# A change to a kernel

A Trainium2 kernel in raw Bass. Each change is traced through the code before it is run; then its result is given, and at the end why.

## The inputs

From the reference program:

~~~python
kernel_name = 'mk_seq_postln_d2_jaxref_r8_50f977'
~~~

The reference program's inputs, by name, type and shape:

~~~text
L0_attn_x: float32 [8, 512, 128]
L0_attn_Wq: float32 [128, 128]
L0_attn_Wm: float32 [128, 128]
L0_attn_W1: float32 [128, 256]
L0_attn_W2: float32 [256, 128]
L0_attn_g1: float32 [128]
L0_attn_b1: float32 [128]
L0_attn_g2: float32 [128]
L0_attn_b2: float32 [128]
L0_ffn_router_w: float32 [64, 128]
L0_ffn_w_gate: float32 [64, 128, 96]
L0_ffn_w_up: float32 [64, 128, 96]
L0_ffn_w_down: float32 [64, 96, 128]
L0_ffn_ws_gate_up: float32 [128, 192]
L0_ffn_ws_down: float32 [96, 128]
L1_attn_ln_w: float32 [128]
L1_attn_ln_b: float32 [128]
L1_attn_Wh: float32 [128, 512]
L1_attn_bh: float32 [512]
L1_attn_Wqk: float32 [128, 128]
L1_attn_bqk: float32 [128]
L1_attn_qk_w: float32 [4, 128]
L1_attn_qk_b: float32 [4, 128]
L1_attn_rel_table: float32 [32]
L1_attn_Wout: float32 [256, 128]
L1_attn_bout: float32 [128]
L1_ffn_Wg: float32 [8, 128]
L1_ffn_W1: float32 [8, 512, 128]
L1_ffn_b1: float32 [8, 512]
L1_ffn_Wo: float32 [128, 256]
L1_ffn_bo: float32 [128]
~~~

## The kernel

This version passes the check below. Parts that the changes do not touch are left out, as marked.

~~~python
import numpy as np
import concourse.bass as bass
from concourse import mybir
from contextlib import ExitStack
F32 = mybir.dt.float32
F32R = mybir.dt.float32r
I32 = mybir.dt.int32
U32 = mybir.dt.uint32
ALU = mybir.AluOpType
ACT = mybir.ActivationFunctionType
AX = mybir.AxisListType
P = 128
B, L, D = 8, 512, 128
T = B * L
NT = L // P
PAIRS = B // 2
EPS = 1e-5
H0, DH = 8, 16
ATTN_EPS = 1e-6
E0, K0N, F0, CAP = 64, 8, 96, 64
EP = E0 // 2
EP_EARLY = 12
AHEAD = 8
ROW = D + E0
NKEY = T * K0N
NEG = -3.0e38
STRUCK = 3.0e38
G, HID, QK = 32, 256, 128
BIAS_SCALE = float(QK) ** 0.5
NBUCKET, MAXDIST = 32, 128
E1, H1 = 8, 256
MASKED = -1e30
NROWS = 5 + 4 + 4 + E1 + 4 * E1
AT = dict(zT=0, accT=(10, 1), out=(11, 2), gate=2, y4=(11, 3), quads=3, gate2=3, v=4, outb=(15, 5), sim=6, off=7, atd=7, av=8, w=9, x3=10, x3T=12, lg=13, y=7, z=11)
GATING = {13: (1, 2, 3, 4), 14: (5, 6, 7, 8), 15: (9, 10, 11)}
GATE_STEPS = 11
def bcast_last(ap, n):
    shape = list(ap.shape) + [n]
    return ap.unsqueeze(len(shape) - 1).broadcast_to(shape)
def bcast_mid(ap, n):
    return ap.unsqueeze(1).broadcast_to([ap.shape[0], n, ap.shape[1]])
def bucket_runs():
    exact = NBUCKET // 2
    runs = []
    for n in range(G):
        if n < exact:
            b = n
        else:
            b = exact + int(np.float32(np.log(np.float32(n) / np.float32(exact))) / np.float32(np.log(MAXDIST / exact))
                            * np.float32(NBUCKET - exact))
            b = min(b, NBUCKET - 1)
        if runs and runs[-1][2] == b:
            runs[-1] = (runs[-1][0], runs[-1][1] + 1, b)
        else:
            runs.append((n, 1, b))
    return runs
def first(f):
    return isinstance(f, int) and f == 0
class StageA:
    N = B
    N_WEIGHTS = 10
    def __init__(self, sb, sem, where):
        self.b = b = {}
        def k(name, shape, dt=F32):
            b[name] = sb("a_" + name, shape, dt, where=where)
# ... lines 66 to 85 left out
    def seq(n):
        return n // 2 + PAIRS * (n % 2)
    def stored(self, eng):
        for u in range(2):
            eng.wait_ge(self.xw_stored[u], 32 * PAIRS)
    def consts(self, pool):
        g, b, s, nc = self.nc.gpsimd, self.b, self.s, self.nc
        c = [0]
        def chain(ins):
            c[0] += 1
            ins.then_inc(s["consts"], 1)
            pool.wait_ge(s["consts"], c[0])
# ... lines 98 to 101 left out
        hi = b["headmask"][:, D:D + H0]
        chain(g.affine_select(out=hm, in_=hm, compare_op=ALU.is_ge, fill=0.0, base=0, pattern=[[-DH, H0], [0, DH]], channel_multiplier=1))
        chain(g.affine_select(out=hm, in_=hm, compare_op=ALU.is_ge, fill=0.0, base=DH - 1, pattern=[[DH, H0], [0, DH]], channel_multiplier=-1))
        chain(g.affine_select(out=hi, in_=hi, compare_op=ALU.is_ge, fill=0.0, base=0, pattern=[[-DH, H0]], channel_multiplier=1))
        chain(g.affine_select(out=hi, in_=hi, compare_op=ALU.is_ge, fill=0.0, base=DH - 1, pattern=[[DH, H0]], channel_multiplier=-1))
        g.memset(b["eps"][:, :], EPS)
        chain(g.memset(b["mhalf"][:, :], -0.5))
# ... lines 109 to 111 left out
        chain(g.memset(b["tri"][:, :], -1.0))
        chain(g.affine_select(out=b["tri"][:, :], in_=b["tri"][:, :], compare_op=ALU.is_ge, fill=0.0, base=0, pattern=[[1, P]], channel_multiplier=-1))
        chain(g.memset(b["tri"][0:E0, E0:P], 0.0))
        chain(g.tensor_copy(b["tri_r"][:, :], b["tri"][:, :]))
        g.iota(b["tok"][:, :], pattern=[[-K0N, L]], base=0, channel_multiplier=0, allow_small_or_imprecise_dtypes=True)
        chain(g.memset(b["one"][:, :], 1.0))
        g.tensor_copy(b["tok_r"][:, :], b["tok"][:, :])
        chain(g.tensor_copy(b["one_r"][:, :], b["one"][:, :]))
        for u in range(2):
            ins = g.iota(b["offs"][u * E0:(u + 1) * E0, :], pattern=[[-K0N * L, PAIRS]], base=NKEY + 1 - K0N * L * PAIRS * u, channel_multiplier=0,
                         allow_small_or_imprecise_dtypes=True)
        chain(ins)
        self.consts_all = c[0]
    def sync_weights(self, sp, i):
        b, s = self.b, self.s
        self.load(sp, 0)
        sp.dma_start(b["Wq"][:, :], i["Wq"]).then_inc(self.x_loaded[0], 16)
        smalls = [(b["Wm"][:, :], i["Wm"]), (b["W1"][:, :], i["W1"]), (b["rw"][:, :], i["router_w"]),
                  (b["W2"][:, :, :], i["W2"].rearrange("(h p) d -> p h d", p=P)),
                  (b["g1"][:, :], i["g1"].partition_broadcast(P)), (b["g2"][:, :], i["g2"].partition_broadcast(P)),
                  (b["b12"][:, 0, :], i["b1"].partition_broadcast(P)), (b["b12"][:, 1, :], i["b2"].partition_broadcast(P))] + i["shared"]
        assert len(smalls) == self.N_WEIGHTS
        for dst, src in smalls:
            sp.dma_start(dst, src).then_inc(s["weights"], 16)
        self.load(sp, 1)
    def wait_x(self, eng, n):
        with_wq = 16 if n % 2 == 0 else 0
        eng.wait_ge(self.x_loaded[n % 2], 16 * (n // 2 + 1) + with_wq)
    def load(self, sp, n):
        u = n % 2
        if n >= 2:
            sp.wait_ge(self.s["xT_mm"], n - 1)
            sp.wait_ge(self.s["r_step"], n - 1)
        sp.dma_start(self.b[f"x{u}"][:, :].rearrange("p (j d) -> p j d", d=D), self.x_view[self.seq(n)]).then_inc(self.x_loaded[u], 16)
    def store(self, sp, n):
        u, at = n % 2, self.seq(n)
        xw = self.b[f"xw{u}"]
        sp.wait_ge(self.s["x1_sb"], n + 1)
        sp.wait_ge(self.s["w_sb"], n + 1)
        sp.dma_start(self.table_view[at], xw[:, :, :]).then_inc(self.xw_stored[u], 16)
        sp.dma_start(self.base_rows[:, at], xw[:, :, 0:D]).then_inc(self.xw_stored[u], 16)
# ... lines 153 to 188 left out
    def act(self, act):
        a, b, s, bank = self.nc.scalar, self.b, self.s, self.bank
        def setup_transposed():
            act.wait_ge(s["setup_pe"], 1)
            a.copy(b["WmT"][:, :], bank[4][:, 0:D]).then_inc(s["setup_act"], 1)
            act.wait_ge(s["setup_pe"], 2)
            a.copy(b["rwT"][:, :], bank[5][:, 0:E0]).then_inc(s["setup_act"], 1)
        def setup_folded():
            act.wait_ge(s["setup_pe"], 3)
            a.copy(b["WmW1"][:, :], bank[4][:, 2 * D:4 * D]).then_inc(s["setup_act"], 1)
        def copy_xT(n):
            act.wait_ge(s["xT_mm"], n + 1)
            if n:
                act.wait_ge(s["q_mm"], n)
            a.copy(b["xT"][:, :], bank[1][:, :]).then_inc(s["xT_sb"], 1)
        copy_xT(0)
        for k in range(self.N + 3):
# ... lines 206 to 261 left out
            n = k - 3
            if 0 <= n < self.N and n % 2:
                act.wait_ge(s["maskT_mm"], n // 2 + 1)
                if n > 1:
# ... lines 266 to 285 left out
    def dve(self, dve):
        v, b, s, bank, pair = self.nc.vector, self.b, self.s, self.bank, self.pair
# ... lines 288 to 301 left out
        for k in range(self.N + 3):
# ... lines 303 to 374 left out
            if n < self.N:
# ... lines 376 to 387 left out
                ins.then_inc(s["msg_sb"], 1)
            if 0 <= m < self.N and m % 2:
                i = m // 2
                if i == 0:
# ... lines 392 to 407 left out
    def pe(self, pe):
        t, b, s, bank, pair, ident = self.nc.tensor, self.b, self.s, self.bank, self.pair, self.ident
        def transposes(dst, src):
            for j in range(NT):
                ins = t.transpose(dst[:, j * P:(j + 1) * P], src(j), ident[:, :])
            return ins
        def tile(name):
            return lambda j: b[name][:, j * D:(j + 1) * D]
        def x_transpose(n):
            self.wait_x(pe, n)
            transposes(bank[1], tile(f"x{n % 2}")).then_inc(s["xT_mm"], 1)
        def setup_transposes():
            pe.wait_ge(s["weights"], 16 * self.N_WEIGHTS)
            t.transpose(bank[4][:, 0:D], b["Wm"][:, :], ident[:, :]).then_inc(s["setup_pe"], 1)
            t.transpose(bank[5][:, 0:E0], b["rw"][:, :], ident[0:E0, 0:E0]).then_inc(s["setup_pe"], 1)
        def setup_fold():
            pe.wait_ge(s["setup_act"], 1)
            t.matmul(bank[4][:, 2 * D:4 * D], b["WmT"][:, :], b["W1"][:, :], start=True, stop=True).then_inc(s["setup_pe"], 1)
        pe.wait_ge(self.ident_ready, 1)
        x_transpose(0)
        for k in range(self.N + 3):
            n = k
            if n < self.N:
                pe.wait_ge(s["xT_sb"], n + 1)
                if n >= 2:
                    pe.wait_ge(s["sqm_sb"], n - 1)
                if n >= 5 and n % 2:
                    pe.wait_ge(s["key_sb"], (n - 3) // 2)
                for j in range(NT):
                    ins = t.matmul(bank[2][:, j * D:(j + 1) * D], b["xT"][:, j * P:(j + 1) * P], b["Wq"][:, :], start=True, stop=True)
                ins.then_inc(s["q_mm"], 1)
                if n == 0:
                    setup_transposes()
            n = k - 1
            if 0 <= n < self.N:
# ... lines 443 to 448 left out
                for h in range(2):
                    t.matmul(bank[5 + h][:, :], b["WmW1"][:, h * D:(h + 1) * D], b["msgT"][:, :], start=True, stop=True).then_inc(s["hT_mm"], 1)
                if n:
                    pe.wait_ge(s["add"], 2 * n - 1)
                for j in range(NT):
                    ins = t.matmul(bank[3][:, j * D:(j + 1) * D], b["msgT"][:, j * P:(j + 1) * P], b["Wmg"][:, :], start=True, stop=True)
                if k < self.N:
                    pe.wait_ge(s["feat_sb"], k + 1)
                    pe.wait_ge(s["q_sb"], k + 1)
                for j in range(NT):
                    ins = t.matmul(bank[2][:, j * D:(j + 1) * D], b["msgT"][:, j * P:(j + 1) * P], b["Wmc"][:, :], start=True, stop=True)
                ins.then_inc(s["m2_mm"], 1)
            n = k
# ... lines 462 to 483 left out
            m = k - 3
            if 0 <= m < self.N and m % 2:
                pe.wait_ge(s["mask_sb"], m + 1)
                if k < self.N:
# ... lines 488 to 490 left out
            if n < self.N:
                pe.wait_ge(s["featT_sb"], n + 1)
                pe.wait_ge(s["kvs_sb"], n + 1)
                for j in range(NT):
                    w = D + H0
                    ins = t.matmul(pair[3][:, j // 2, (j % 2) * w:(j % 2 + 1) * w], b["featT"][:, j * P:(j + 1) * P], b["kvs"][:, :], start=True, stop=True)
                ins.then_inc(s["num_mm"], 1)
            n = k - 2
# ... lines 499 to 501 left out
            if k + 1 < self.N:
                if 0 <= m and m % 2:
                    pe.wait_ge(s["maskT_sb"], m // 2 + 1)
                x_transpose(k + 1)
            if 0 <= m < self.N and m % 2:
                pe.wait_ge(s["maskT_sb"], m // 2 + 1)
                if k - 1 < self.N:
                    pe.wait_ge(s["sqm_sb"], k)
                if m == 1:
                    pe.wait_ge(s["consts"], self.consts_all)
                t.matmul(bank[2][:, :], b["one_r"][:, :], b["tok_r"][:, :], start=True, stop=False)
                t.matmul(bank[2][:, :], b["tri_r"][:, :], b["maskT"][:, :], start=False, stop=True).then_inc(s["rank_mm"], 1)
            if 0 <= n < self.N:
                at = self.seq(n)
# ... lines 516 to 522 left out
                for j in range(NT):
                    ins = t.matmul(bank[5][:, j * E0:(j + 1) * E0], self.x1T_all[:, at * L + j * P:at * L + (j + 1) * P], b["rwT"][:, :], start=True, stop=True)
                ins.then_inc(s["lgt_mm"], 1)
            n = k
# ... lines 527 to 531 left out
class StageC:
    def __init__(self, nc, sb, sem):
        self.nc = nc
        keep = {}
        def k(name, shape, dt=F32):
            keep[name] = sb("c_" + name, shape, dt)
        k("rows", [NROWS, D]); k("cols", [P, NROWS]); k("whqk", [P, 2 * HID + QK])
        k("wh_hi", [P, 2 * HID + QK], F32R); k("wh_lo", [P, 2 * HID + QK], F32R)
        k("bias_row", [1, 2 * HID + QK]); k("last", [1, P]); k("shift", [P, P])
        k("quadw", [P, 2]); k("quadb", [P, 2])
# ... lines 542 to 558 left out
        def k(name, shape, dt=F32):
            b[name] = sb("c_" + name, shape, dt)
# ... lines 561 to 598 left out
        for dst, src in loads:
            sp.dma_start(dst, src).then_inc(self.setup_loaded, 16)
    def setup_sync_skew(self, sp):
        k, G2 = self.k, 2 * G - 1
        sp.wait_ge(self.setup_pool, self.pool_ext)
        sp.dma_start(self.skew.unsqueeze(0), k["ext"][0:1, 0:G2].unsqueeze(1).broadcast_to([1, G, G2])).then_inc(self.setup_skew, 16)
        sp.wait_ge(self.setup_skew, 16)
        sp.wait_ge(self.setup_pool, self.pool_masked)
        src = bass.AP(tensor=self.skew.tensor, offset=G - 1, ap=[[G2 - 1, G], [1, G]])
        for q in range(P // G):
            sp.dma_start(k["biasT"][q * G:(q + 1) * G, q * G:(q + 1) * G], src).then_inc(self.setup_skew, 16)
    def setup_pool_early(self, pool):
        g, k = self.nc.gpsimd, self.k
        c = [0]
        def chain(ins):
            c[0] += 1
            ins.then_inc(self.setup_pool, 1)
            pool.wait_ge(self.setup_pool, c[0])
# ... lines 617 to 634 left out
        chain(g.tensor_copy(k["shift"][:, :], self.ident[:, :]))
        chain(g.affine_select(out=k["shift"][:, 0:P - 1], in_=k["shift"][:, 0:P - 1], compare_op=ALU.not_equal, fill=-1.0, base=1 - P,
                              pattern=[[0, P - 1]], channel_multiplier=1))
        chain(g.tensor_scalar(k["wg8c"][:, :], k["wg8"][:, :], k["wg8"][:, D - 1:D], None, ALU.subtract))
# ... lines 639 to 641 left out
    def setup_pool_w1(self, pool):
        g, k, chain = self.nc.gpsimd, self.k, self.pool_chain
        pool.wait_ge(self.w1_loaded, 16)
        chain(g.tensor_copy(k["w127"][:, :], k["w1n"][:, :, D - 1]))
        for q in range(4):
            c = slice(8 * q, 8 * q + 8)
            ins = g.tensor_tensor(k["w1n"][:, c, 0:D - 1], k["w1n"][:, c, 0:D - 1], bcast_last(k["w127"][:, c], D - 1), ALU.subtract)
        chain(ins)
    def setup_pool_scale(self, pool):
        g, k, chain = self.nc.gpsimd, self.k, self.pool_chain
        cols = k["cols"]
        pool.wait_ge(self.act_setup, 1)
        g.tensor_scalar(k["shift"][:, 0:P - 1], k["shift"][:, 0:P - 1], cols[:, 0:1], None, ALU.mult)
        chain(g.tensor_copy(k["shift"][:, P - 1:P], cols[:, 1:2]))
        self.pool_shift = self.pool_c[0]
        pool.wait_ge(self.act_setup, 2)
        chain(g.tensor_copy(k["wh_hi"][:, :], k["whqk"][:, :]))
        chain(g.tensor_copy(k["w1n"][:, :, D - 1], cols[:, 21:53]))
        self.pool_w1 = self.pool_c[0]
    def setup_pool_late(self, pool):
        g, k, chain = self.nc.gpsimd, self.k, self.pool_chain
        cols = k["cols"]
        chain(g.tensor_tensor(k["wh_lo"][:, :], k["whqk"][:, :], k["wh_hi"][:, :].bitcast(F32), ALU.subtract))
        g.tensor_scalar(k["quadw"][:, :], cols[:, 5:7], 1.0 / G, None, ALU.mult)
        g.tensor_scalar(k["quadb"][:, :], cols[:, 9:11], 1.0 / G, None, ALU.mult)
        chain(g.tensor_copy(k["wg_hi"][:, :], k["wgT"][:, :]))
        chain(g.tensor_tensor(k["wg_lo"][:, :], k["wgT"][:, :], k["wg_hi"][:, :].bitcast(F32), ALU.subtract))
        pool.wait_ge(self.setup_skew, 16 * (1 + P // G))
        chain(g.affine_select(out=k["biasT"][:, :], in_=k["biasT"][:, :], compare_op=ALU.is_ge, fill=MASKED, base=0,
                              pattern=[[1, P]], channel_multiplier=-1))
        self.pool_done = self.pool_c[0]
    def setup_pe(self, pe):
        t, k, bank = self.nc.tensor, self.k, self.bank
# ... lines 675 to 682 left out
        for dst, c in ((bank[7][:, 0:2 * HID], slice(0, 2 * HID)), (bank[3][:, 384:384 + QK], slice(2 * HID, 2 * HID + QK))):
            t.matmul(dst, k["shift"][:, :], k["whqk"][:, c], start=True, stop=False)
            ins = t.matmul(dst, k["last"][:, :], k["bias_row"][:, c], start=False, stop=True)
        ins.then_inc(self.setup_cols, 1)
    def setup_act(self, act):
        a, k, bank = self.nc.scalar, self.k, self.bank
        act.wait_ge(self.setup_cols, 1)
        a.copy(k["cols"][:, :], bank[3][:, 0:NROWS])
        a.copy(k["wgT"][:, :], bank[3][:, 64:64 + E1])
        a.copy(k["woT"][:, :, :], bank[3][:, 128:128 + 2 * D].rearrange("p (h d) -> p h d", h=2)).then_inc(self.act_setup, 1)
        act.wait_ge(self.setup_cols, 2)
        a.copy(k["whqk"][:, 0:2 * HID], bank[7][:, 0:2 * HID])
        a.copy(k["whqk"][:, 2 * HID:], bank[3][:, 384:384 + QK]).then_inc(self.act_setup, 1)
    @staticmethod
    def bodies(eng, body):
        body(eng, 0, 1, r=0)
        body(eng, 1, 0, r=1, a=0)
        body(eng, 0, 1, r=2, a=1, f=0)
        with eng.Fori(0, (B - 4) // 2) as i:
            k = 2 * i
            body(eng, 1, 0, r=k + 3, a=k + 2, f=k + 1, t=k)
            body(eng, 0, 1, r=k + 4, a=k + 3, f=k + 2, t=k + 1)
        body(eng, 1, 0, r=B - 1, a=B - 2, f=B - 3, t=B - 4)
        body(eng, 0, 1, a=B - 1, f=B - 2, t=B - 3)
        body(eng, 1, 0, f=B - 1, t=B - 2)
        body(eng, 0, 1, t=B - 1)
    def sync(self, sp):
# ... lines 710 to 713 left out
        def body(sp, ur, ua, r=None, a=None, f=None, t=None):
            if r is not None and not (isinstance(r, int) and r == B - 1):
                if first(r):
                    sp.wait_ge(s["y"], 1)
                else:
# ... lines 719 to 729 left out
    def load_contrib(self, sp, r):
        src = self.contrib_view[r] if isinstance(r, int) else self.contrib_view[bass.ds(r, 1)].rearrange("o p j d -> (o p) j d")
        sp.dma_start(self.b["c"][:, :, :], src).then_inc(self.contrib_loaded, 16)
    def store_out(self, sp, f, u, half):
        dst = self.out_view[f] if isinstance(f, int) else self.out_view[bass.ds(f, 1)].rearrange("o p j d -> (o p) j d")
        src = self.b[f"outb{u}"][:, :].rearrange("p (j d) -> p j d", d=D)
        j = slice(2 * half, 2 * half + 2)
        sp.dma_start(dst[:, j, :], src[:, j, :]).then_inc(self.out_stored[u], 16)
    def pool(self, pool):
        g, b, s, k = self.nc.gpsimd, self.b, self.s, self.k
        def rstd(name, n, step, at, done, j=slice(0, NT)):
            var = b["mv_" + name][:, :].rearrange("p (j t) -> p j t", t=2)[:, j, 1]
            rs = b["rs_" + name][:, j]
            pool.wait_ge(s["mv_" + name], n)
            g.tensor_tensor(rs, var, k["eps"][:, j], ALU.add).then_inc(s[step], 1)
            pool.wait_ge(s[step], at)
            g.tensor_tensor(rs, rs, k["mhalf"][:, j], ALU.pow).then_inc(s[done], 1)
        def rstd_f(t, half):
            n = 2 * t + (half + 1)
            rstd("f", n, "rf_step", n, "rs_f", slice(2 * half, 2 * half + 2))
        def add_experts(f, uf, *which):
            for i in which:
                half, e = i // 7, i % 7 + 1
                pool.wait_ge(s["g"], 16 * f + (8 * half + e + 1))
                if e >= 2:
                    pool.wait_ge(s["acc"], 14 * f + i)
                acc = b[f"acc{uf}"][:, 2 * half:2 * half + 2, :]
                g.tensor_tensor(acc, acc, b["g"][:, (2 * uf + i) % 4, :, :], ALU.add).then_inc(s["acc"], 1)
# ... lines 758 to 764 left out
        def body(pool, ur, ua, r=None, a=None, f=None, t=None):
            c = b["c"]
            uf = ur
            summed = r is None or first(r)
            if not summed:
                pool.wait_ge(self.contrib_loaded, 16 * r)
# ... lines 771 to 818 left out
    def act(self, act):
        a_, b, s, k, bank = self.nc.scalar, self.b, self.s, self.k, self.bank
        cols, SIG = k["cols"], ACT.Sigmoid
        X, Y, Z = bank[5], bank[6], bank[7]
# ... lines 823 to 825 left out
        act.wait_ge(s["pad"], 2)
        def gate(a, step, src):
            if step >= 2:
                act.wait_ge(s["prod5"], 5 * a + (step - 1))
            a_.activation(b[f"sgt{step % 2}"][:, :], src[:, :], SIG).then_inc(s["sig5"], 1)
        def sig(f, q):
            act.wait_ge(s["u_mm"], 16 * f + (q + 1))
            if q >= 2 or not first(f):
                act.wait_ge(s["g"], 16 * f + (q - 1))
            a_.activation(b[f"sg{q % 2}"][:, :, :], self.pair[q % 2][:, :, H1:2 * H1], SIG).then_inc(s["sig"], 1)
        def body(act, ur, ua, r=None, a=None, f=None, t=None):
            uf = ur
            for q in range(2 * E1):
                if f is not None:
                    sig(f, q)
                if a is not None and q == AT["gate"]:
                    act.wait_ge(s["gate_mm"], 3 * a + 1)
                    gate(a, 0, X)
                for n, half in ((f, 0), (t, 1)):
                    if n is not None and q == AT["accT"][half]:
                        act.wait_ge(s["accT_mm"], 2 * n + (half + 1))
                        a_.copy(b["accT"][:, :], bank[4][:, :]).then_inc(s["accT"], 1)
                if a is not None:
                    if q == AT["zT"]:
                        act.wait_ge(s["zT_mm"], a + 1)
                        a_.copy(b["zh"][0:P - 1, :], X[0:P - 1, :]).then_inc(s["zh"], 1)
                    if q == AT["gate"]:
                        act.wait_ge(s["gate_mm"], 3 * a + 2)
                        gate(a, 1, Z)
                    if q == AT["v"]:
                        act.wait_ge(s["v_mm"], 2 * a + 1)
                        gate(a, 3, Z)
                        act.wait_ge(s["v_mm"], 2 * a + 2)
                        gate(a, 4, Y)
                    if q == AT["quads"]:
                        act.wait_ge(s["prod5"], 5 * a + 2)
# ... lines 862 to 865 left out
                    if q == AT["gate2"]:
                        act.wait_ge(s["gate_mm"], 3 * a + 3)
                        gate(a, 2, X)
                    if q == AT["sim"]:
                        act.wait_ge(s["off_mm"], 2 * a + 1)
# ... lines 871 to 881 left out
                    if q == AT["lg"]:
                        act.wait_ge(s["gate_step"], GATE_STEPS * a + 2)
                        a_.activation(b["s1"][:, :], b["dif"][:, :], SIG)
                        a_.activation(b["s2"][:, :], b["dif"][:, :], SIG, scale=-1.0).then_inc(s["sig_d"], 1)
                if r is not None and q == AT["z"]:
                    act.wait_ge(s["rz_step"], 9 * r + 5)
                    for j in range(NT):
# ... lines 889 to 892 left out
    def dve(self, dve):
        v, b, s, k, bank = self.nc.vector, self.b, self.s, self.k, self.bank
        cols = k["cols"]
        X, Y, Z = bank[5], bank[6], bank[7]
        def stats(name, src, n, tiles=range(NT)):
            st = b["st_" + name][:, :].rearrange("p (j t) -> p j t", t=6)
            mv = b["mv_" + name][:, :].rearrange("p (j t) -> p j t", t=2)
            for j in tiles:
                ins = v.bn_stats(st[:, j, :], src[:, j * D:(j + 1) * D])
            ins.then_inc(s["st_" + name], 1)
            dve.wait_ge(s["st_" + name], n)
            v.memset(self.landing(), 0.0)
            for j in tiles:
                ins = v.bn_aggr(mv[:, j, :], st[:, j, :])
            ins.then_inc(s["mv_" + name], 1)
        dve.wait_ge(self.rows_scattered, 16 * EP)
        def w1_low(q):
            dve.wait_ge(s["w1_hi"], q + 1)
            v.tensor_tensor(b["w1_lo"][:, q, :], bank[q % 4][:, :], b["w1_hi"][:, q, :].bitcast(F32), ALU.subtract).then_inc(s["w1_lo"], 1)
# ... lines 912 to 935 left out
        def norm(name, dst, src, rs, done, tiles=range(NT)):
            mv = b["mv_" + name][:, :].rearrange("p (j t) -> p j t", t=2)
            for j in tiles:
                ins = v.tensor_scalar(dst[:, j * D:(j + 1) * D], src[:, j * D:(j + 1) * D], mv[:, j, 0:1], rs[:, j:j + 1], ALU.subtract, ALU.mult)
            if done is not None:
                ins.then_inc(done, 1)
        def prod(a, step, src, dst):
            dve.wait_ge(s["sig5"], 5 * a + (step + 1))
            v.tensor_tensor(dst, src[:, :], b[f"sgt{step % 2}"][:, :], ALU.mult).then_inc(s["prod5"], 1)
        def unit(f, uf, q):
            half, e = divmod(q, E1)
            i = 7 * half + e - 1
            dve.wait_ge(s["sig"], 16 * f + (q + 1))
            if e and (i >= 4 or not first(f)):
                dve.wait_ge(s["acc"], 14 * f + (i - 3))
            for x in range(2):
                j = 2 * half + x
                dst = b["g"][:, (2 * uf + i) % 4, x, :] if e else b[f"acc{uf}"][:, j, :]
                ins = v.scalar_tensor_tensor(out=dst, in0=self.pair[q % 2][:, x, 0:H1], scalar=b[f"comb{uf}"][:, j * E1 + e:j * E1 + e + 1],
                                             in1=b[f"sg{q % 2}"][:, x, :], op0=ALU.mult, op1=ALU.mult)
            ins.then_inc(s["g"], 1)
# ... lines 957 to 976 left out
        def half_norm(t, ut, half):
            dve.wait_ge(s["rs_f"], 2 * t + (half + 1))
            dve.wait_ge(self.out_stored[ut], 16 * (t - ut) + 16)
            norm("f", b[f"outb{ut}"], bank[4], b["rs_f"], s["outb"], range(2 * half, 2 * half + 2))
        def gating(a, ua, step):
            def t3(ap):
                return ap.rearrange("p (j e) -> p j e", e=E1)
# ... lines 984 to 1019 left out
        def body(dve, ur, ua, r=None, a=None, f=None, t=None):
            uf = ur
            for q in range(2 * E1):
                if f is not None:
                    if q == 0:
                        dve.wait_ge(s["gate_step"], GATE_STEPS * f + GATE_STEPS)
                    unit(f, uf, q)
                if a is not None and q == AT["x3"]:
                    dve.wait_ge(s["rs_a"], a + 1)
                    norm("a", b[f"x3{ua}"], X, b["rs_a"], s["x3"])
                if t is not None and q == AT["y4"][1]:
                    half_sum(t, ua, 1)
                if t is not None and q == AT["outb"][1]:
                    half_norm(t, ua, 1)
                if f is not None and q == AT["y4"][0]:
                    half_sum(f, uf, 0)
                if a is not None:
                    if q == AT["zT"]:
                        dve.wait_ge(s["zh"], a + 1)
                        v.tensor_tensor(b["zl"][0:P - 1, :], X[0:P - 1, :], b["zh"][0:P - 1, :].bitcast(F32), ALU.subtract).then_inc(s["zl"], 1)
                    if q == AT["gate"]:
                        prod(a, 0, X, b["gateT"][:, 0, :])
                        prod(a, 1, Z, b["qkT"][:, :])
# ... lines 1043 to 1047 left out
                    if q == AT["sim"]:
                        dve.wait_ge(s["diag_mm"], a + 1)
                        t_, ml = b["t"][:, :, :], Y[:, :].rearrange("p (j i) -> p j i", i=P)
                        v.tensor_tensor(t_, X[:, :].rearrange("p (j i) -> p j i", i=P), bcast_mid(k["biasT"][:, :], NT), ALU.add).then_inc(s["t1"], 1)
                        v.tensor_tensor(ml, ml, bcast_mid(k["ltmask"][:, :], NT), ALU.mult).then_inc(s["ml"], 1)
                    if q == AT["atd"]:
                        t_, ml = b["t"][:, :, :], Y[:, :].rearrange("p (j i) -> p j i", i=P)
                        dve.wait_ge(s["ml"], a + 1)
                        dve.wait_ge(s["t2"], a + 1)
                        v.tensor_tensor(t_, b["rl"][:, :, :], ml, ALU.add).then_inc(s["atd"], 1)
                    if q == AT["av"]:
                        for h, src in ((0, Y), (1, Z)):
                            dve.wait_ge(s["av_mm"], 2 * a + (h + 1))
                            v.tensor_tensor(b["goT"][:, h, :], src[:, :], b["gateT"][:, h, :], ALU.mult).then_inc(s["go"], 1)
                    if q == AT["w"]:
                        dve.wait_ge(s["x2"], a + 1)
                        dve.wait_ge(s["w_mm"], a + 1)
                        v.tensor_tensor(X[:, :], b[f"x2{ua}"][:, :], X[:, :], ALU.add).then_inc(s["y3"], 1)
                        dve.wait_ge(s["y3"], a + 1)
                        v.memset(self.landing(), 0.0)
                        stats("a", X, a + 1)
                    if q == AT["x3T"]:
                        dve.wait_ge(s["x3h"], a + 1)
                        v.tensor_tensor(b[f"x3l{ua}"][0:P - 1, :], Y[0:P - 1, :], b[f"x3h{ua}"][0:P - 1, :].bitcast(F32), ALU.subtract).then_inc(s["x3l"], 1)
                    for step in GATING.get(q, ()):
                        gating(a, ua, step)
                if f is not None and q == AT["outb"][0]:
                    half_norm(f, uf, 0)
                if r is not None and q == AT["y"] and not first(r):
                    dve.wait_ge(s["y"], r + 1)
                    v.memset(self.landing(), 0.0)
                    stats("r", b["y"], r + 1)
        self.bodies(dve, body)
    def pe(self, pe):
        t, b, s, k, bank = self.nc.tensor, self.b, self.s, self.k, self.bank
        X, Y, Z = bank[5], bank[6], bank[7]
        ident = self.ident
        def split3(dst, w_hi, w_lo, x_hi, x_lo, start=True, stop=True):
            t.matmul(dst, w_hi, x_hi, start=start, stop=False)
            t.matmul(dst, w_hi, x_lo, start=False, stop=False)
            return t.matmul(dst, w_lo, x_hi, start=False, stop=stop)
        pe.wait_ge(self.y_sb, EP)
        pe.wait_ge(self.setup_pool, self.pool_w1)
        for q in range(8):
            if q >= 4:
                pe.wait_ge(s["w1_lo"], q - 3)
            for c in range(4):
                ins = t.transpose(bank[q % 4][:, c * P:(c + 1) * P], k["w1n"][:, 4 * q + c, :], ident[:, :])
            ins.then_inc(s["w1_mm"], 1)
        pe.wait_ge(self.setup_pool, self.pool_done)
        def up(f, uf, q):
            half, e = divmod(q, E1)
            if q >= 2 or not first(f):
                pe.wait_ge(s["g"], 16 * f + (q - 1))
            if q == 0 and first(f):
                pe.wait_ge(s["w1_lo"], 8)
            for x in range(2):
                j = 2 * half + x
                tok = slice(j * P, (j + 1) * P)
                ins = split3(self.pair[q % 2][:, x, :], b[f"x3h{uf}"][:, tok], b[f"x3l{uf}"][:, tok], b["w1_hi"][:, e, :], b["w1_lo"][:, e, :])
            ins.then_inc(s["u_mm"], 1)
        def body(pe, ur, ua, r=None, a=None, f=None, t=None):
            t_, t = t, self.nc.tensor
            uf = ur
            zh, zl = b["zh"], b["zl"]
            hi, lo = k["wh_hi"], k["wh_lo"]
            for q in range(2 * E1):
                if f is not None:
                    up(f, uf, q)
                if a is not None and q == AT["zT"]:
                    pe.wait_ge(s["z"], a + 1)
                    for j in range(NT):
                        ins = t.transpose(X[:, j * P:(j + 1) * P], b[f"z{ua}"][:, j * D:(j + 1) * D], ident[:, :])
                    ins.then_inc(s["zT_mm"], 1)
                if a is not None and q == AT["gate"]:
                    pe.wait_ge(s["zl"], a + 1)
                    split3(X[:, :], hi[:, HID:HID + P], lo[:, HID:HID + P], zh[:, :], zl[:, :]).then_inc(s["gate_mm"], 1)
                if a is not None and q == AT["gate"]:
                    if not first(a):
                        pe.wait_ge(s["gate_step"], GATE_STEPS * a)
                    split3(Z[:, :], hi[:, 2 * HID:], lo[:, 2 * HID:], zh[:, :], zl[:, :]).then_inc(s["gate_mm"], 1)
                for n, un, half in ((f, uf, 0), (t_, ua, 1)):
                    if n is not None and q == AT["accT"][half]:
                        pe.wait_ge(s["acc"], 14 * n + 7 * (half + 1))
                        if half or not first(n):
                            pe.wait_ge(s["outb"], 2 * n + half)
                        for x in range(2):
                            for h in range(2):
                                c = slice((2 * x + h) * P, (2 * x + h + 1) * P)
                                ins = t.transpose(bank[4][:, c], b[f"acc{un}"][:, 2 * half + x, h * P:(h + 1) * P], ident[:, :])
                        ins.then_inc(s["accT_mm"], 1)
                    if n is not None and q == AT["out"][half]:
                        pe.wait_ge(s["accT"], 2 * n + (half + 1))
                        for x in range(2):
                            j = 2 * half + x
                            for h in range(2):
                                c = slice((2 * x + h) * P, (2 * x + h + 1) * P)
                                ins = t.matmul(bank[4][:, j * D:(j + 1) * D], b["accT"][:, c], k["woT"][:, h, :], start=(h == 0), stop=(h == 1))
                        ins.then_inc(s["out_mm"], 1)
                if a is not None:
                    if q == AT["v"]:
                        pe.wait_ge(s["prod5"], 5 * a + 2)
                        for j in (2, 3, 0, 1):
                            dst = (Y, Z)[j // 2][:, (j % 2) * HID:(j % 2 + 1) * HID]
                            tok = slice(j * P, (j + 1) * P)
                            ins = split3(dst, zh[:, tok], zl[:, tok], hi[:, 0:HID], lo[:, 0:HID])
                            if j % 2:
                                ins.then_inc(s["v_mm"], 1)
                    if q == AT["gate2"]:
                        pe.wait_ge(s["prod5"], 5 * a + 1)
                        split3(X[:, :], hi[:, HID + P:2 * HID], lo[:, HID + P:2 * HID], zh[:, :], zl[:, :]).then_inc(s["gate_mm"], 1)
                    if q == AT["sim"]:
                        pe.wait_ge(s["quads"], a + 1)
                        pe.wait_ge(s["prod5"], 5 * a + 5)
                        for j in range(NT):
                            tok = slice(j * P, (j + 1) * P)
                            t.matmul(X[:, tok], b["qk"][:, tok], b["qq"][:, tok], start=True, stop=True)
                            ins = t.matmul(Y[:, tok], b["lk"][:, tok], b["lq"][:, tok], start=True, stop=True)
                        ins.then_inc(s["diag_mm"], 1)
                        t.matmul(Z[:, 0:384], b["lk"][:, 0:P], b["lq"][:, P:L], start=True, stop=True)
                        t.matmul(Z[:, 384:512], b["lk"][:, 2 * P:3 * P], b["lq"][:, 3 * P:L], start=True, stop=True).then_inc(s["off_mm"], 1)
                    if q == AT["off"]:
                        pe.wait_ge(s["t1"], a + 1)
                        t.matmul(X[:, 0:256], b["lk"][:, P:2 * P], b["lq"][:, 2 * P:L], start=True, stop=True).then_inc(s["off_mm"], 1)
                    if q == AT["av"]:
                        pe.wait_ge(s["atd"], a + 1)
                        pe.wait_ge(s["off2"], a + 1)
                        for h, dst in ((0, Y), (1, Z)):
                            c = slice(h * P, (h + 1) * P)
                            t.matmul(dst[:, P:L], b["v"][:, 0, c], b["off1"][:, 0:384], start=True, stop=False, skip_group_check=True)
                            t.matmul(dst[:, 0:P], b["v"][:, 0, c], b["t"][:, 0, :], start=False, stop=False, skip_group_check=True)
                            t.matmul(dst[:, 2 * P:L], b["v"][:, 1, c], b["off2"][:, 0:256], start=False, stop=False, skip_group_check=True)
                            t.matmul(dst[:, 3 * P:L], b["v"][:, 2, c], b["off1"][:, 384:512], start=False, stop=False, skip_group_check=True)
                            for j in range(1, NT):
                                ins = t.matmul(dst[:, j * P:(j + 1) * P], b["v"][:, j, c], b["t"][:, j, :], start=False, stop=(j == NT - 1), skip_group_check=True)
                            ins.then_inc(s["av_mm"], 1)
                    if q == AT["w"]:
                        pe.wait_ge(s["go"], 2 * a + 2)
                        for j in range(NT):
                            for h in range(2):
                                ins = t.matmul(X[:, j * D:(j + 1) * D], b["goT"][:, h, j * P:(j + 1) * P], k["wout"][:, h, :], start=(h == 0), stop=(h == 1))
                        ins.then_inc(s["w_mm"], 1)
                    if q == AT["x3T"]:
                        pe.wait_ge(s["x3"], a + 1)
                        for j in range(NT):
                            ins = t.transpose(Y[:, j * P:(j + 1) * P], b[f"x3{ua}"][:, j * D:(j + 1) * D], ident[:, :])
                        ins.then_inc(s["x3T_mm"], 1)
                    if q == AT["lg"]:
                        pe.wait_ge(s["x3l"], a + 1)
                        xh, xl = b[f"x3h{ua}"], b[f"x3l{ua}"]
                        for j in range(NT):
                            tok = slice(j * P, (j + 1) * P)
                            ins = split3(Z[:, j * E1:(j + 1) * E1], xh[:, tok], xl[:, tok], k["wg_hi"][:, :], k["wg_lo"][:, :])
                        ins.then_inc(s["lg_mm"], 1)
        self.bodies(pe, body)
def build(nc, x_in, Wq, Wm, W1, W2, g1, b1, g2, b2, router_w, w_gate, w_up, w_down, ws_gate_up, ws_down,
          ln_w, ln_b, Wh, bh, Wqk, bqk, qk_w, qk_b, rel_table, Wout, bout, Wg, W1e, b1e, Wo, bo, out):
    ctx = ExitStack()
    with ctx:
        def scope():
            return ExitStack()
        def sb(name, shape, dt=F32, where=ctx):
            return where.enter_context(nc.sbuf_tensor(name, shape, dt))
        def sem(name):
            return ctx.enter_context(nc.semaphore(name))
        table = nc.dram_tensor("token_rows", (T + 1, ROW), F32, kind="Internal").ap()
        contrib = nc.dram_tensor("routed_rows", (NKEY, D), F32, kind="Internal").ap()
        ident = sb("ident", [P, P])
        base_all = sb("base_all", [P, B, NT * D])
        landing_all = sb("landing", [P, 96])
        cells = iter(range(96))
        def landing():
            c = next(cells)
            return landing_all[:, c:c + 1]
        C = StageC(nc, sb, sem)
        AB = scope()
        x1T_all = sb("x1T_all", [P, T], where=AB)
        y_all = x1T_all
        rows_all = sb("rows_all", [P, EP * ROW], where=AB)
        ZCOLS = 4096
        zeros = rows_all[:, 0:ZCOLS]
        keyT = sb("keyT", [P, T // 2], where=AB)
        cand = sb("cand", [P, CAP], where=AB)
        both = sb("both", [E0, 2 * CAP], where=AB)
        slot_key = sb("slot_key", [E0, CAP], where=AB)
        dest_row = sb("dest_row", [P, EP], U32, where=AB)
        tok_row = sb("tok_row", [P, EP], U32, where=AB)
        wgu_e = sb("wgu_early", [P, 2 * EP_EARLY, 2, F0], where=AB)
        wd_e = sb("wd_early", [F0, 2 * EP_EARLY, D], where=AB)
        wsgu_sb = sb("wsgu_sb", [P, 2 * F0], where=AB)
        wsd_sb = sb("wsd_sb", [F0, D], where=AB)
        xgT = [sb(f"xgT{b}", [P, P], where=AB) for b in range(2)]
        sil = [sb(f"sil{b}", [F0, P], where=AB) for b in range(2)]
        hexp = [sb(f"hexp{b}", [F0, P], where=AB) for b in range(2)]
        A = scope()
        SA = StageA(sb, sem, A)
        A.close()
        late = scope()
        wgu_l = sb("wgu_late", [P, 2 * (EP - EP_EARLY), 2, F0], where=late)
# ... lines 1247 to 1250 left out
        pair = [ctx.enter_context(nc.psum_tensor(f"pair{k}", [P, 2, 512], F32)) for k in range(4)]
        bank = [pair[k // 2][:, k % 2, :] for k in range(8)]
# ... lines 1253 to 1258 left out
        NZ = NKEY * D // (P * ZCOLS)
        def carve(k, cols, parts=P):
            return rows_all[0:parts, k * 512:k * 512 + cols]
# ... lines 1262 to 1265 left out
        def late_early(pair):
            if pair < EP_EARLY:
                return wgu_e[:, 2 * pair:2 * pair + 2], wd_e[:, 2 * pair:2 * pair + 2]
            k = 2 * (pair - EP_EARLY)
            return wgu_l[:, k:k + 2], wd_l[:, k:k + 2]
        def expert_silu(act, m):
            act.wait_ge(s_["gu_mm"], m + 1)
            if m >= 2:
                act.wait_ge(s_["hexp_sb"], m - 1)
            nc.scalar.activation(sil[m % 2][:, :], bank[2 + m % 2][0:F0, 0:P], ACT.Silu).then_inc(s_["sil_sb"], 1)
        def expert_weigh(dve, m):
            dve.wait_ge(s_["y_mm"], m + 1)
            for h in range(2):
                part = slice(h * CAP, (h + 1) * CAP)
                w = rows_all[part, m * ROW + D + 2 * m + h:m * ROW + D + 2 * m + h + 1]
                ins = nc.vector.tensor_scalar(y_all[part, m * D:(m + 1) * D], bank[4 + m % 2][part, 0:D], w, None, ALU.mult)
            ins.then_inc(s_["y_sb"], 1)
        def expert_up(pe, m):
            wgu, _ = late_early(m)
            pe.wait_ge(s_["xgT_sb"], m + 1)
            if m >= 2:
                pe.wait_ge(s_["hexp_sb"], m - 1)
            for gu in range(2):
                for h in range(2):
                    ins = nc.tensor.matmul(bank[2 + m % 2][0:F0, gu * P + h * CAP:gu * P + (h + 1) * CAP], wgu[:, h, gu, :],
                                           xgT[m % 2][:, h * CAP:(h + 1) * CAP], start=True, stop=True)
            ins.then_inc(s_["gu_mm"], 1)
        def expert_down(pe, m):
            _, wd = late_early(m)
            pe.wait_ge(s_["hexp_sb"], m + 1)
            if m >= 2:
                pe.wait_ge(s_["y_sb"], m - 1)
            for h in range(2):
                ins = nc.tensor.matmul(bank[4 + m % 2][h * CAP:(h + 1) * CAP, 0:D], hexp[m % 2][:, h * CAP:(h + 1) * CAP], wd[:, h, :],
                                       start=True, stop=True)
            ins.then_inc(s_["y_mm"], 1)
        C.pair = pair
        C.bank, C.ident, C.landing, C.base_all = bank, ident, landing, base_all
# ... lines 1304 to 1306 left out
        C.skew = nc.dram_tensor("bias_rows", (G, 2 * G - 1), F32, kind="Internal").ap()
# ... lines 1308 to 1311 left out
        SA.nc, SA.bank, SA.pair, SA.ident, SA.ident_ready = nc, bank, pair, ident, s_["ident_ready"]
# ... lines 1313 to 1318 left out
        def _(pool):
            g = nc.gpsimd
            count = [0]
            def chain(ins):
                count[0] += 1
                ins.then_inc(s_["pool_setup"], 1)
                pool.wait_ge(s_["pool_setup"], count[0])
            chain(g.memset(ident[:, :], 0.0))
            g.affine_select(out=ident[:, :], in_=ident[:, :], compare_op=ALU.not_equal, fill=1.0, base=0,
                            pattern=[[-1, P]], channel_multiplier=1).then_inc(s_["ident_ready"], 1)
            g.memset(zeros, 0.0).then_inc(s_["zero_tile"], 1)
            SA.consts(pool)
            SA.pool(pool, lambda: C.setup_pool_early(pool))
            def shared_product(n, u):
                pool.wait_ge(s_["su_sb"], n)
                g.tensor_tensor(shs[u], sgs[u], sus[u], ALU.mult).then_inc(s_["sh_sb"], 1)
            def base_sum(b, n, u):
                pool.wait_ge(s_["ysh_sb"], n)
                dst = base_all[:, b, :] if isinstance(b, int) else base_all[:, bass.ds(b, 1), :].rearrange("p o d -> p (o d)")
                g.tensor_tensor(dst, dst, yss[u], ALU.add).then_inc(s_["base_sb"], 1)
# ... lines 1339 to 1355 left out
            def gather(m):
                if m >= 8:
                    pool.wait_ge(gathered[m % 8], 16 * (m // 8))
                g.indirect_dma_start(rows_all[:, m * ROW:(m + 1) * ROW], None, table,
                                     bass.IndirectOffsetOnAxis(ap=tok_row[:, m:m + 1], axis=0)).then_inc(gathered[m % 8], 16)
            def scatter(m):
                pool.wait_ge(s_["y_sb"], m + 1)
                g.indirect_dma_start(contrib, bass.IndirectOffsetOnAxis(ap=dest_row[:, m:m + 1], axis=0),
                                     y_all[:, m * D:(m + 1) * D], None, bounds_check=NKEY - 1, oob_is_err=False).then_inc(s_["rows_scattered"], 16)
# ... lines 1365 to 1371 left out
        def _(sp):
# ... lines 1373 to 1377 left out
            def zero(k):
                sp.dma_start(zero_view[k].rearrange("o p f -> (o p) f"), zeros).then_inc(s_["zeros_written"], 16)
            def early_gate_up():
                n = 2 * EP_EARLY
                sp.dma_start(wgu_e[:, :, 0, :], w_gate[0:n].rearrange("e p f -> p e f")).then_inc(s_["early_weights"], 16)
                sp.dma_start(wgu_e[:, :, 1, :], w_up[0:n].rearrange("e p f -> p e f")).then_inc(s_["early_weights"], 16)
            def early_down():
                sp.dma_start(wd_e[:, :, :], w_down[0:2 * EP_EARLY].rearrange("e p f -> p e f")).then_inc(s_["early_weights"], 16)
                sp.dma_start(C.k["w1n"][:, :, :], W1e.rearrange("e (c p) d -> p (e c) d", p=P)).then_inc(C.w1_loaded, 16)
# ... lines 1387 to 1401 left out
            KL = EP - EP_EARLY
# ... lines 1403 to 1415 left out
            def shared_up(n, u):
                act.wait_ge(s_["sg_mm"], n)
                a.activation(sgs[u], bank[4 * u][0:F0, :], ACT.Silu)
                a.copy(sus[u], bank[4 * u + 1][0:F0, :]).then_inc(s_["su_sb"], 1)
            def shared_down(n, u):
                act.wait_ge(s_["ysh_mm"], n)
                a.copy(yss[u], bank[4 * u + 2][:, :]).then_inc(s_["ysh_sb"], 1)
# ... lines 1423 to 1443 left out
            def step(ins):
                rounds[0] += 1
                ins.then_inc(s_["round_done"], 1)
                dve.wait_ge(s_["round_done"], rounds[0])
# ... lines 1448 to 1475 left out
        def _(pe):
# ... lines 1477 to 1480 left out
            def shared_up(b, u):
                xs = x1T_all[:, b * L:(b + 1) * L] if isinstance(b, int) else x1T_all[:, bass.ds(b * L, L)]
                t.matmul(bank[4 * u][0:F0, :], wsgu_sb[:, 0:F0], xs, start=True, stop=True)
                t.matmul(bank[4 * u + 1][0:F0, :], wsgu_sb[:, F0:2 * F0], xs, start=True, stop=True).then_inc(s_["sg_mm"], 1)
            def shared_down(n, u):
                pe.wait_ge(s_["sh_sb"], n)
                for j in range(NT):
                    ins = t.matmul(bank[4 * u + 2][:, j * D:(j + 1) * D], shs[u][:, j * P:(j + 1) * P], wsd_sb[:, :], start=True, stop=True)
                ins.then_inc(s_["ysh_mm"], 1)
            pe.wait_ge(SA.s["x1T_kept"], B)
# ... lines 1491 to 1514 left out
_INS = ["L0_attn_x", "L0_attn_Wq", "L0_attn_Wm", "L0_attn_W1", "L0_attn_W2", "L0_attn_g1", "L0_attn_b1", "L0_attn_g2",
# ... lines 1516 to 1519 left out
def kernel(**inputs):
# ... lines 1521 to 1524 left out
    for name in _INS:
        a = np.ascontiguousarray(inputs[name])
        arrays[f"in_{name}"] = a
        args.append(nc.dram_tensor(f"in_{name}", a.shape, mybir.dt.from_np(a.dtype), kind="ExternalInput").ap())
    out = nc.dram_tensor("out_0", (B, L, D), F32, kind="ExternalOutput").ap()
# ... lines 1530 to 1533 left out
~~~

## The check

Each version is built for the chip and then run in the instruction-level simulator with its race detector on. The run must end, and the outputs must be finite and agree with the reference within bounds. A version can fail by a data race, a semaphore race, a deadlock, NaN or inf, wrong values, a read of memory that it has not written, or a refusal by the build. The simulator fills memory that was never written with NaN and refuses most reads of bytes that still belong to an earlier tile.

## Change 1, to the kernel above

~~~diff
--- before.py
+++ after.py
@@ -1095,6 +1095,9 @@
                 ins = t.transpose(bank[q % 4][:, c * P:(c + 1) * P], k["w1n"][:, 4 * q + c, :], ident[:, :])
             ins.then_inc(s["w1_mm"], 1)
         pe.wait_ge(self.setup_pool, self.pool_done)
+        def fill(n):
+            for _ in range(n):
+                t.matmul(bank[4][:, :], k["wh_hi"][:, 0:P], k["wh_hi"][:, 0:512], start=True, stop=True)
         def up(f, uf, q):
             half, e = divmod(q, E1)
             if q >= 2 or not first(f):
@@ -1114,11 +1117,16 @@
             for q in range(2 * E1):
                 if f is not None:
                     up(f, uf, q)
+                ramp = f is None
+                if ramp and q == AT["zT"]:
+                    fill(28)
                 if a is not None and q == AT["zT"]:
                     pe.wait_ge(s["z"], a + 1)
                     for j in range(NT):
                         ins = t.transpose(X[:, j * P:(j + 1) * P], b[f"z{ua}"][:, j * D:(j + 1) * D], ident[:, :])
                     ins.then_inc(s["zT_mm"], 1)
+                if ramp and q == AT["gate"]:
+                    fill(4)
                 if a is not None and q == AT["gate"]:
                     pe.wait_ge(s["zl"], a + 1)
                     split3(X[:, :], hi[:, HID:HID + P], lo[:, HID:HID + P], zh[:, :], zl[:, :]).then_inc(s["gate_mm"], 1)
@@ -1157,6 +1165,8 @@
                         pe.wait_ge(s["prod5"], 5 * a + 1)
                         split3(X[:, :], hi[:, HID + P:2 * HID], lo[:, HID + P:2 * HID], zh[:, :], zl[:, :]).then_inc(s["gate_mm"], 1)
                     if q == AT["sim"]:
+                        if ramp:
+                            fill(9)
                         pe.wait_ge(s["quads"], a + 1)
                         pe.wait_ge(s["prod5"], 5 * a + 5)
                         for j in range(NT):
@@ -1170,6 +1180,8 @@
                         pe.wait_ge(s["t1"], a + 1)
                         t.matmul(X[:, 0:256], b["lk"][:, P:2 * P], b["lq"][:, 2 * P:L], start=True, stop=True).then_inc(s["off_mm"], 1)
                     if q == AT["av"]:
+                        if ramp:
+                            fill(5)
                         pe.wait_ge(s["atd"], a + 1)
                         pe.wait_ge(s["off2"], a + 1)
                         for h, dst in ((0, Y), (1, Z)):
@@ -1188,11 +1200,15 @@
                                 ins = t.matmul(X[:, j * D:(j + 1) * D], b["goT"][:, h, j * P:(j + 1) * P], k["wout"][:, h, :], start=(h == 0), stop=(h == 1))
                         ins.then_inc(s["w_mm"], 1)
                     if q == AT["x3T"]:
+                        if ramp:
+                            fill(16)
                         pe.wait_ge(s["x3"], a + 1)
                         for j in range(NT):
                             ins = t.transpose(Y[:, j * P:(j + 1) * P], b[f"x3{ua}"][:, j * D:(j + 1) * D], ident[:, :])
                         ins.then_inc(s["x3T_mm"], 1)
                     if q == AT["lg"]:
+                        if ramp:
+                            fill(4)
                         pe.wait_ge(s["x3l"], a + 1)
                         xh, xl = b[f"x3h{ua}"], b[f"x3l{ua}"]
                         for j in range(NT):
~~~

### Trace

1. The diff, hunk by hunk.
 - Hunk 1 adds `fill(n)`: n matmuls into `bank[4][:, :]`, stationary `k["wh_hi"][:, 0:P]`, moving `k["wh_hi"][:, 0:512]`, `start=True, stop=True`, no wait and no increment.
 - Hunk 2 adds `ramp = f is None` in the tensor engine's `body`, `fill(28)` at q = `AT["zT"]` = 0 and `fill(4)` at q = `AT["gate"]` = 2. Neither is under `a is not None`.
 - Hunk 3 adds `fill(9)` at `sim` (q=6), under `a is not None`.
 - Hunk 4 adds `fill(5)` at `av` (q=8), likewise.
 - Hunk 5 adds `fill(16)` at `x3T` (q=12) and `fill(4)` at `lg` (q=13), likewise.

2. Are the operands of `fill` legal and written? `wh_hi` is declared `[P, 2 * HID + QK]` = [128, 640] F32R, so columns 0:128 and 0:512 are inside it. Output is 512 fp32, one 2 KiB bank, fp32 in PSUM. The writer is `chain(g.tensor_copy(k["wh_hi"][:, :], k["whqk"][:, :]))` in `setup_pool_scale`. The call sits after `pe.wait_ge(self.setup_pool, self.pool_done)`, and `pool_done` is the count reached in `setup_pool_late`, whose own products read `wh_hi`. That count covers the copy, and the same bytes feed `split3` as `hi`. Closed.

3. In which bodies is `ramp` true? `bodies` gives:
 - `body(eng, 0, 1, r=0)`: f None, a None, t None.
 - `body(eng, 1, 0, r=1, a=0)`: f None, t None.
 - `body(eng, 0, 1, r=2, a=1, f=0)` and every `Fori` body: f set.
 - `r=B-1, a=B-2, f=B-3, t=B-4`, then `a=B-1, f=B-2, t=B-3`, then `f=B-1, t=B-2`: f set.
 - `body(eng, 0, 1, t=B - 1)`: f None, a None, t = 7.
 So `ramp` holds in three bodies: the first two, and also the drain body at the end, where t = 7 is still live.

4. Who uses `bank[4]` in stage C? The tensor engine writes it in the `accT` transposes and in the `out` matmuls. ScalarE reads it by `a_.copy(b["accT"][:, :], bank[4][:, :])`. VectorE reads it by `norm("f", b[f"outb{ut}"], bank[4], b["rs_f"], s["outb"], ...)` in `half_norm`. `half_sum` is left out, so nothing is taken from it.

5. First ramp body (r=0): 28 fills at q=0 and 4 at q=2. There are no f and no t, so no stage C access to bank 4 is pending. Earlier users: `expert_weigh` reads `bank[4 + m % 2]` and then increments `y_sb`, and `pe.wait_ge(self.y_sb, EP)` covers all 32. The shared product's read of `bank[4 * u]` by ScalarE comes before `su_sb`, which leads through `sh_sb` to the tensor engine's `pe.wait_ge(s_["sh_sb"], n)`. Closed as far as the printed lines go; the setup code for bank use is partly left out.

6. Second ramp body (r=1, a=0): fills at q = 0, 2, 6, 8, 12, 13. Again f and t are None, so neither the `accT` copy nor `half_norm` runs. X, Y and Z are banks 5, 6, 7, and `up` on pairs 0 and 1 (banks 0 to 3) is absent. The first real writer of bank 4 is the `accT` transpose of f=0 at q=10 in the next body, on the same engine. The Trainium skill's TensorE page says MATMULs start and complete in program order, so that transpose lands last. Closed for hunks 3, 4 and 5, which need `a` set and so run only here.

7. Drain body, q=0: what is pending on bank 4? The body before it has f = 7, t = 6. There, at q=11 (`AT["out"][0]`), the tensor engine writes `bank[4][:, 0:256]` for f=7, half 0. On VectorE, `if f is not None and q == AT["outb"][0]: half_norm(f, uf, 0)` with `outb=(15, 5)` reads `bank[4]` columns 0:256 at q=15, after `unit(f, uf, 15)` and after waiting for `rs_f` >= 15. Its last instruction raises `outb` to 2·7+1 = 15.

8. What holds the tensor engine between the `out` matmuls and `fill(28)`? After q=11 it runs `up` for q = 12 to 15. The strongest wait is at q=15: `pe.wait_ge(s["g"], 16 * f + (q - 1))` = 16·7+14 = 126, which is `unit` q=13 done. VectorE still has units 14 and 15 to do before `half_norm`, and unit 15 itself needs `sig` of the `up` at q=15. The `a` branches are absent in that body, and the t branches of q=1 and q=2 lie earlier. The drain body's `up` is absent because f is None.

9. Could a later wait cover it? The original first access of the drain body to bank 4 is at q=1: `pe.wait_ge(s["acc"], 14 * n + 7 * (half + 1))` = 112 and `if half or not first(n): pe.wait_ge(s["outb"], 2 * n + half)` = 15. That second wait is exactly the guard for `half_norm(7, ·, 0)`. `fill(28)` stands at q=0, in front of it. So 28 writes over all 512 columns of bank 4, with `start=True`, run with nothing ordering them against VectorE's reads of columns 0:256. The skill's PSUM page says a TensorE write beside a VectorE read on one bank × quadrant is not arbitrated and raises a collision error.

10. Drain body, q=2: `fill(4)` follows the `accT` transposes of t=7, half 1 (q=1). ScalarE's copy waits `accT_mm` >= 16 and then reads all of bank 4, raising `accT` to 16. The tensor engine's wait for that, `pe.wait_ge(s["accT"], 2 * n + (half + 1))`, sits in the `out` branch, which comes after the fill in the code at q=2. So these four writes are also unordered with a read, and the transposed accumulators can be overwritten before the copy. A second finding of the same kind.

11. Do the fills affect counts? They increment nothing and wait for nothing, so no cycle over semaphores arises and no count shifts.

12. Weighing: the operands are sound and the two start-up bodies are harmless, but the condition `f is None` also matches the last body. There bank 4 still holds f=7's half 0 result awaiting `half_norm`, and then the transposes awaiting the copy. The missing order is there on every schedule; wrong values in the last batch would follow, yet the race detector should meet the unordered accesses first. The forecast is a data race on bank 4 between the fills and VectorE's (then ScalarE's) reads.

Verdict before the run: it fails with a data race (chance of passing: 3 in 100).

### Result

The version failed with a data race.

~~~text
PsumBankConflict: PSUM bank conflict (core 0): DVE READ(pair2) and the earlier PE WRITE(pair2) both use PSUM bank 4, partitions 0-31, and nothing orders them: the earlier instruction is PE instruction #2405 and engine DVE is only synchronized with PE instructions through #2382.
Prior Instruction I-7700 :  PE Matmult out=[dt.float32@pair2_set:[[1024, 128], [1, 512]]] in=[dt.float32r@c_wh_hi_set:[[640, 128], [1, 512]], dt.float32r@c_wh_hi_set:[[640, 128], [1, 128]]] start_tensor_calc=True stop_tensor_calc=True tile_size=(128, 128) tile_position=(0, 0) 
Current Instruction I-4962 : DVE TensorScalarPtr wait:S[out_stored1]>=112 out=[dt.float32@c_outb1_set:[[512, 128], [1, 128]]] in=[dt.float32@pair2_set:[[1024, 128], [1, 128]], dt.float32@c_mv_f_set:[[8, 128], [1, 1]], dt.float32@c_rs_f_set:[[4, 128], [1, 1]]] op0=AluOpType.subtract reverse0=False op1=AluOpType.mult reverse1=False apply_transpose=False is_tensor_scalar_addr=False is_scalar_tensor_tensor=False is_tensor_tensor_scan=False negate_second_output=False 
~~~

## Trying a fix

Steps 7 to 9 found it. `out_stored1` >= 112 = 16·(7−1)+16 marks f=7's `half_norm`; PE #2405 lies 23 past #2382, fitting `fill(28)` in the drain body. `ramp` must exclude that body, which also removes step 10's `fill(4)`.

~~~diff
--- before.py
+++ after.py
@@ -1118,5 +1118,5 @@
                 if f is not None:
                     up(f, uf, q)
-                ramp = f is None
+                ramp = f is None and t_ is None
                 if ramp and q == AT["zT"]:
                     fill(28)
~~~

In the tensor engine's `body` the parameter t is kept as `t_`, so the condition now holds only for r=0 and r=1, a=0; the drain body has `t_` = 7. All start-up fills stay. No semaphore count changes and no memory is added. What remains is an earlier reader of bank 4 in left-out lines, which the later run through these bodies without a report makes unlikely. Chance of passing: 95 in 100.

The patched version passed the check.

The pass confirms that no conflict is left once the drain body has no fills, the r=0 and r=1 fills included. The patched version was not run on a chip. The patch cures the fault and adds no wait or order; it gives up 32 fills in the drain body, `fill(28)` and `fill(4)`. Removing `fill(4)` there was not tested alone.

## Why change 1 failed

Two engines that touch one PSUM bank in the same quadrant need an order between them, by the check's bank conflict and the PSUM page of the Trainium skill. Before the change, the drain body's first tensor write to bank 4 stood behind `pe.wait_ge(s["outb"], 2 * n + half)`, which covers the half 0 read. A chip would be exposed too: such a collision raises an error, and the colliding reader mostly gets wrong data.

The trace in hindsight. Steps 7 to 9 decided it: the half 0 read at q=15 is unguarded until the `outb` wait, which stands after `fill(28)`. The message names a fill and batch 7's `half_norm`. Both halves of that batch wait for the same 112, so that the read is half 0's is taken from the order in the code.

Step 10's second fault, `fill(4)` at q=2 ahead of the wait for ScalarE's `accT` copy, agrees with the code but was not run alone. The patched version lacks it, since `t_` is set in the drain body. Step 12's wrong values were not seen, because the run stopped at the conflict.

Step 5 rested partly on left-out setup lines. The patched version keeps the fills of the r=0 body and passes, which supports that step for the simulator, as it does step 6 for the r=1 body.

To carry over. When filler matmuls write a bank under a condition such as `f is None`, list every body that meets it, the drain body included, and check that each fill is ordered, by a wait already in front of it or by a new one, after every use by another engine of what that bank still holds.
